# A change to a kernel

A Trainium2 kernel in Tile. Each change is traced through the code before it is run; then its result is given, and at the end why.

## The inputs

From the reference program:

~~~python
kernel_name = 'mk_adj_preln_d2_adj_512_d2737d'
def setup_inputs(seed: int = 0):
    np.random.seed(seed)
    _w = jnp.asarray
    def _rec_inputs():
        import jax
        import jax.numpy as jnp
        _gk = jax.random.key(seed)
        x = 7.22e-05 + 1 * jax.random.normal(jax.random.fold_in(_gk, 1), (64, 256, 512), jnp.float32)
        _a = jax.random.bernoulli(jax.random.fold_in(_gk, 2), 0.03125, (256, 256))
        _af = _a.astype(jnp.float32)
        adj = _af
        return x, adj
    x, adj = _rec_inputs()
    def _L0_gnn_setup():
        import jax, jax.numpy as jnp
        import numpy as np
        B, N, D = (8, 2048, 512)
        key = jax.random.key(seed)
        k1, k2, k3, k4, k5 = jax.random.split(key, 5)
        neuron_states = jax.random.normal(k1, (B, N, D), dtype=jnp.float32)
        adjacency = jax.random.randint(k2, (N, N), 0, 2).astype(jnp.float32)
        scale = 1.0 / np.sqrt(D)
        Wq = jax.random.normal(k3, (D, D), dtype=jnp.float32) * scale
        Wk = jax.random.normal(k4, (D, D), dtype=jnp.float32) * scale
        Wv = jax.random.normal(k5, (D, D), dtype=jnp.float32) * scale
        return {'neuron_states': neuron_states, 'adjacency': adjacency, 'Wq': Wq, 'Wk': Wk, 'Wv': Wv}
    _L0_gnn_all = _L0_gnn_setup()
    _L0_gnn_in = {k: v for k, v in _L0_gnn_all.items() if k in ('Wq', 'Wk', 'Wv', )}
    del _L0_gnn_all
    def _L1_gnn_setup():
        import jax, jax.numpy as jnp
        import numpy as np
        B, N, D, O = (8, 4096, 512, 512)
        key = jax.random.key(seed)
        k1, k2, k3, k4 = jax.random.split(key, 4)
        x = jax.random.normal(k1, (B, N, D), dtype=jnp.float32)
        adj = jax.random.uniform(k2, (N, N), dtype=jnp.float32)
        weight = jax.random.normal(k3, (D, O), dtype=jnp.float32) * 0.02
        bias = jax.random.normal(k4, (O,), dtype=jnp.float32) * 0.02
        return {'x': x, 'adj': adj, 'weight': weight, 'bias': bias}
    _L1_gnn_all = _L1_gnn_setup()
    _L1_gnn_in = {k: v for k, v in _L1_gnn_all.items() if k in ('weight', 'bias', )}
    del _L1_gnn_all
    return {
        "x": x,
        "adj": adj,
        "L0_gnn_Wq": _L0_gnn_in["Wq"],
        "L0_gnn_Wk": _L0_gnn_in["Wk"],
        "L0_gnn_Wv": _L0_gnn_in["Wv"],
        "L1_gnn_weight": _L1_gnn_in["weight"],
        "L1_gnn_bias": _L1_gnn_in["bias"],
    }
~~~

## The kernel

This version passes the check below.

~~~python
from contextlib import ExitStack
import concourse.bass as bass
import concourse.tile as tile
from concourse import mybir
from concourse.bass import ts
from concourse.masks import make_identity
from concourse._compat import with_exitstack
F32 = mybir.dt.float32
AF = mybir.ActivationFunctionType
ALU = mybir.AluOpType
EPS = 1e-5
@with_exitstack
def kernel_body(
    ctx: ExitStack,
    tc: tile.TileContext,
    x: bass.AP,
    adj: bass.AP,
    wq: bass.AP,
    wk: bass.AP,
    wv: bass.AP,
    weight: bass.AP,
    bias: bass.AP,
    out: bass.AP,
):
    nc = tc.nc
    P = 128
    B, N, D = x.shape
    DC = D // P
    NC = N // P
    NB = 2
    TC = NB * NC
    T = NB * N
    NP = B // NB
    HD = D // 2
    HT_ = T // 2
    HC = DC // 2
    xs = x.rearrange("(i b) (c p) d -> i p b c d", b=NB, p=P)
    outs = out.rearrange("(i b) (c p) d -> i p b c d", b=NB, p=P)
    const = ctx.enter_context(tc.tile_pool(name="const", bufs=1))
    xpool = ctx.enter_context(tc.tile_pool(name="xpool", bufs=5))
    work = ctx.enter_context(tc.tile_pool(name="work", bufs=1))
    small = ctx.enter_context(tc.tile_pool(name="small", bufs=3))
    ps_t = ctx.enter_context(tc.tile_pool(name="ps_t", bufs=1, space=bass.MemoryType.PSUM))
    ps_m = ctx.enter_context(tc.tile_pool(name="ps_m", bufs=6, space=bass.MemoryType.PSUM))
    ps_n = ctx.enter_context(tc.tile_pool(name="ps_n", bufs=1, space=bass.MemoryType.PSUM))
    X, H, HT, HS, G, V, R, H2, Y, YS = ({} for _ in range(10))
    def load(i):
        X[i] = xpool.tile([P, NB, NC, D], F32, tag="x", name=f"x_{i}")
        nc.sync.dma_start(out=X[i], in_=xs[i])
    load(0)
    ident = const.tile([P, P], F32, name="ident")
    make_identity(nc, ident)
    ones = const.tile([P, 1], F32, name="ones")
    nc.gpsimd.memset(ones, 1.0)
    wq_sb = work.tile([P, DC, D], F32, tag="g", name="wq_sb")
    wk_sb = work.tile([P, DC, D], F32, tag="v", name="wk_sb")
    wv_sb = work.tile([P, DC, D], F32, tag="yt", name="wv_sb")
    nc.scalar.dma_start(out=wq_sb, in_=wq.rearrange("(c p) d -> p c d", p=P))
    nc.scalar.dma_start(out=wk_sb, in_=wk.rearrange("(c p) d -> p c d", p=P))
    nc.scalar.dma_start(out=wv_sb, in_=wv.rearrange("(c p) d -> p c d", p=P))
    adj_sb = const.tile([P, NC, N], F32, name="adj_sb")
    nc.gpsimd.dma_start(out=adj_sb, in_=adj.rearrange("(c p) n -> p c n", p=P))
    w_sb = const.tile([P, DC, D], F32, name="w_sb")
    nc.gpsimd.dma_start(out=w_sb, in_=weight.rearrange("(c p) d -> p c d", p=P))
    bias_bc = const.tile([P, D], F32, name="bias_bc")
    nc.gpsimd.dma_start(
        out=bias_bc, in_=bass.AP(tensor=bias.tensor, offset=bias.offset, ap=[[0, P], [1, D]])
    )
    def flat(t):
        return t.rearrange("p b c d -> p (b c) d")
    def right_operands(w, name):
        def blk(j, k):
            return w[:, j * HC : (j + 1) * HC, k * HD : (k + 1) * HD]
        t = [const.tile([P, HC, HD], F32, name=f"{name}_t{n}") for n in range(1, 5)]
        nc.vector.tensor_sub(t[0], blk(0, 1), blk(0, 0))
        nc.vector.tensor_sub(t[1], blk(1, 1), t[0])
        nc.vector.tensor_sub(t[2], blk(1, 1), blk(0, 1))
        nc.vector.tensor_sub(t[3], blk(1, 0), t[1])
        return {1: blk(0, 0), 2: blk(1, 0), 3: blk(1, 1), 4: t[3], 5: t[0], 6: t[1], 7: t[2]}
    def left_blocks(at):
        return lambda i, j: at[:, j * HC : (j + 1) * HC, i]
    def left_sums(at, tag, i):
        s = work.tile([P, 4, HC, HT_], F32, tag=tag, name=f"{tag}_{i}")
        a = left_blocks(at)
        nc.vector.tensor_add(s[:, 0], a(1, 0), a(1, 1))
        nc.vector.tensor_sub(s[:, 1], s[:, 0], a(0, 0))
        nc.vector.tensor_sub(s[:, 2], a(0, 0), a(1, 0))
        nc.vector.tensor_sub(s[:, 3], a(0, 1), s[:, 1])
        return s
    def left_operands(at, s):
        a = left_blocks(at)
        return {1: a(0, 0), 2: a(0, 1), 3: s[:, 3], 4: a(1, 1), 5: s[:, 0], 6: s[:, 1], 7: s[:, 2]}
    def winograd(product, take):
        bank_a = ps_m.tile([P, 512], F32, tag="pm", name="bank_a")
        bank_c = ps_m.tile([P, 512], F32, tag="pm", name="bank_c")
        bank_b = ps_m.tile([P, 512], F32, tag="pm", name="bank_b")
        product(bank_a, 1, True)
        take(0, 0, bank_a, True)
        product(bank_c, 5, True)
        take(1, 1, bank_c, True)
        product(bank_a, 6, False)
        take(0, 1, bank_a, True)
        product(bank_c, 3, False)
        take(0, 1, bank_c, False)
        product(bank_a, 7, False)
        take(1, 1, bank_a, False)
        product(bank_b, 2, True)
        take(0, 0, bank_b, False)
        product(bank_a, 4, False)
        take(1, 0, bank_a, True)
    def product_tokens_moving(left, right):
        def product(bank, n, start):
            for e in range(HC):
                for d in range(HC):
                    nc.tensor.matmul(
                        bank[:, e * HT_ : (e + 1) * HT_], right[n][:, d, ts(e, P)], left[n][:, d, :],
                        start=(start and e == 0 and d == 0), stop=(d == HC - 1),
                        skip_group_check=True,
                    )
        return product
    def product_weights_moving(left, right):
        def product(bank, n, start):
            for b in range(NB):
                for d in range(HC):
                    nc.tensor.matmul(
                        bank[:, b * HD : (b + 1) * HD], left[n][:, d, ts(b, P)], right[n][:, d, :],
                        start=(start and b == 0 and d == 0), stop=(d == HC - 1),
                        skip_group_check=True,
                    )
        return product
    def norm_relu(dst, src):
        st = small.tile([P, TC, 6], F32, tag="st", name="st")
        mv = small.tile([P, TC, 2], F32, tag="mv", name="mv")
        rs = small.tile([P, TC], F32, tag="rs", name="rs")
        nb = small.tile([P, TC], F32, tag="nb", name="nb")
        for c in range(TC):
            nc.vector.bn_stats(st[:, c, :], src[:, c, :])
            nc.vector.bn_aggr(mv[:, c, :], st[:, c, :])
        nc.vector.tensor_scalar(rs, mv[:, :, 1], 0.0, EPS, op0=ALU.max, op1=ALU.add)
        nc.scalar.activation(rs, rs, AF.Sqrt)
        nc.vector.reciprocal(rs, rs)
        nc.vector.scalar_tensor_tensor(nb, mv[:, :, 0], -1.0, rs, op0=ALU.mult, op1=ALU.mult)
        for c in range(TC):
            nc.scalar.activation(
                dst[:, c, :], src[:, c, :], AF.Relu, bias=nb[:, c : c + 1], scale=rs[:, c : c + 1]
            )
    def ln0(i):
        H[i] = work.tile([P, TC, D], F32, tag="h", name=f"h_{i}")
        norm_relu(H[i], flat(X[i]))
    def transposes(i):
        h = H.pop(i)
        HT[i] = work.tile([P, DC, NC, NB * P], F32, tag="ht", name=f"ht_{i}")
        for d in range(DC):
            pt = ps_t.tile([P, T], F32, tag="pt", name="pt")
            for half in range(NC):
                for b in range(NB):
                    nc.tensor.transpose(
                        pt[:, ts(half * NB + b, P)], h[:, b * NC + half, ts(d, P)], ident
                    )
            nc.scalar.copy(HT[i][:, d].rearrange("p h t -> p (h t)"), pt)
        HS[i] = left_sums(HT[i], "hs", i)
    def project_g(i):
        G[i] = work.tile([P, DC, NC, HT_], F32, tag="g", name=f"g_{i}")
        def take(t, k, bank, first):
            dst = G[i][:, k * HC : (k + 1) * HC, t, :]
            src = bank.rearrange("p (e t) -> p e t", e=HC)
            if first:
                nc.scalar.copy(dst, src)
            else:
                nc.vector.tensor_add(dst, src, dst)
        winograd(product_tokens_moving(left_operands(HT[i], HS[i]), m_right), take)
    def project_v(i):
        V[i] = work.tile([P, NB, NC, D], F32, tag="v", name=f"v_{i}")
        def take(t, k, bank, first):
            dst = V[i][:, :, t, k * HD : (k + 1) * HD]
            src = bank.rearrange("p (b e) -> p b e", b=NB)
            if first:
                nc.scalar.copy(dst, src)
            else:
                nc.vector.tensor_add(dst, src, dst)
        winograd(product_weights_moving(left_operands(HT[i], HS.pop(i)), wv_right), take)
    def scores(i):
        ht, g = HT.pop(i), G.pop(i).rearrange("p e h (b n) -> p e h b n", b=NB)
        rel = work.tile([P, NB, NC, N], F32, tag="rel", name=f"rel_{i}")
        sq = work.tile([P, NB, NC, N], F32, tag="sq", name=f"sq_{i}")
        for b in range(NB):
            pm = ps_m.tile([P, NC, N], F32, tag="pm", name="prel")
            for m in range(NC):
                for e in range(DC):
                    nc.tensor.matmul(
                        pm[:, m, :], ht[:, e, m, ts(b, P)], g[:, e, :, b, :],
                        start=(e == 0), stop=(e == DC - 1),
                    )
            nc.vector.tensor_mul(rel[:, b], pm, adj_sb)
            nc.scalar.activation(sq[:, b], rel[:, b], AF.Square)
        R[i] = (rel, sq)
    def attend(i):
        (rel, sq), v, xt = R.pop(i), flat(V.pop(i)), flat(X[i])
        pu = []
        for b in range(NB):
            for n in range(NC):
                pm = ps_m.tile([P, 512], F32, tag="pm", name="pu")
                for m in range(NC):
                    nc.tensor.matmul(
                        pm[:, :D], rel[:, b, m, ts(n, P)], v[:, b * NC + m, :],
                        start=(m == 0), stop=(m == NC - 1),
                    )
                pu.append(pm)
        pn = ps_n.tile([P, TC], F32, tag="pn", name="pn")
        for b in range(NB):
            for n in range(NC):
                c = b * NC + n
                for m in range(NC):
                    nc.tensor.matmul(
                        pn[:, c : c + 1], sq[:, b, m, ts(n, P)], ones,
                        start=(m == 0), stop=(m == NC - 1),
                    )
        rn = small.tile([P, TC], F32, tag="rn", name="rn")
        nc.scalar.activation(rn, pn, AF.Sqrt)
        nc.vector.reciprocal(rn, rn)
        for c in range(TC):
            nc.vector.scalar_tensor_tensor(
                xt[:, c, :], pu[c][:, :D], rn[:, c : c + 1], xt[:, c, :],
                op0=ALU.mult, op1=ALU.add,
            )
    def ln1(i):
        H2[i] = work.tile([P, TC, D], F32, tag="h2", name=f"h2_{i}")
        xt = flat(X[i])
        norm_relu(H2[i], xt)
        for c in range(TC):
            nc.gpsimd.tensor_tensor(xt[:, c, :], xt[:, c, :], bias_bc, ALU.add)
    def gather(i):
        h2 = H2.pop(i)
        Y[i] = work.tile([P, DC, NC, NB, P], F32, tag="yt", name=f"yt_{i}")
        for b in range(NB):
            for d0 in range(0, DC, 2):
                pm = ps_m.tile([P, 2, N], F32, tag="pm", name="py")
                for d in range(2):
                    for m in range(NC):
                        nc.tensor.matmul(
                            pm[:, d, :], h2[:, b * NC + m, ts(d0 + d, P)], adjt_sb[:, m, :],
                            start=(m == 0), stop=(m == NC - 1),
                        )
                nc.scalar.copy(
                    Y[i][:, d0 : d0 + 2, :, b, :], pm.rearrange("p d (h n) -> p d h n", h=NC)
                )
        Y[i] = Y[i].rearrange("p d h b n -> p d h (b n)")
    def gather_sums(i):
        YS[i] = left_sums(Y[i], "ys", i)
    def mix(i):
        xt = X.pop(i)
        def take(t, k, bank, first):
            dst = xt[:, :, t, k * HD : (k + 1) * HD]
            nc.vector.tensor_add(dst, bank.rearrange("p (b e) -> p b e", b=NB), dst)
        winograd(product_weights_moving(left_operands(Y.pop(i), YS.pop(i)), w_right), take)
        nc.gpsimd.dma_start(out=outs[i], in_=xt)
    m_sb = const.tile([P, DC, D], F32, name="m_sb")
    for d in range(DC):
        pm = ps_m.tile([P, 512], F32, tag="pm", name="pw")
        for e in range(DC):
            nc.tensor.matmul(
                pm[:, :D], wq_sb[:, e, ts(d, P)], wk_sb[:, e, :],
                start=(e == 0), stop=(e == DC - 1),
            )
        nc.scalar.copy(m_sb[:, d, :], pm[:, :D])
    m_right = right_operands(m_sb, "m")
    wvt_sb = const.tile([P, DC, D], F32, name="wvt_sb")
    for d in range(DC):
        pt = ps_m.tile([P, 512], F32, tag="pm", name="ptw")
        for e in range(DC):
            nc.tensor.transpose(pt[:, ts(e, P)], wv_sb[:, e, ts(d, P)], ident)
        nc.scalar.copy(wvt_sb[:, d, :], pt[:, :D])
    wv_right = right_operands(wvt_sb, "wv")
    adjt_sb = const.tile([P, NC, N], F32, name="adjt_sb")
    pt = ps_m.tile([P, 512], F32, tag="pm", name="pta")
    for m in range(NC):
        for n in range(NC):
            nc.tensor.transpose(pt[:, m * N + n * P : m * N + (n + 1) * P], adj_sb[:, n, ts(m, P)], ident)
    nc.scalar.copy(adjt_sb, pt[:, : NC * N].rearrange("p (m n) -> p m n", m=NC))
    w_right = right_operands(w_sb, "w")
    ln0(0)
    for j in (1, 2):
        if j < NP:
            load(j)
    transposes(0)
    project_g(0)
    project_v(0)
    if NP > 1:
        ln0(1)
    for i in range(NP):
        nxt = i + 1 < NP
        if i + 3 < NP:
            load(i + 3)
        scores(i)
        if i > 0:
            gather_sums(i - 1)
        if nxt:
            transposes(i + 1)
        if i > 0:
            mix(i - 1)
        attend(i)
        if nxt:
            project_g(i + 1)
        ln1(i)
        if nxt:
            project_v(i + 1)
        if i + 2 < NP:
            ln0(i + 2)
        gather(i)
    gather_sums(NP - 1)
    mix(NP - 1)
_INS = ["x", "adj", "L0_gnn_Wq", "L0_gnn_Wk", "L0_gnn_Wv", "L1_gnn_weight", "L1_gnn_bias"]
_OUTS = [((64, 256, 512), "float32")]
def kernel(**inputs):
    import numpy as _np
    import concourse.bacc as _bacc
    import concourse.tile as _tile
    from concourse import mybir as _mybir
    from concourse.bass_utils import run_bass_kernel_spmd as _run
    nc = _bacc.Bacc("TRN2", target_bir_lowering=False, num_devices=1)
    arrays, args = {}, []
    for name in _INS:
        a = _np.ascontiguousarray(inputs[name])
        arrays[f"in_{name}_dram"] = a
        args.append(nc.dram_tensor(f"in_{name}_dram", a.shape, _mybir.dt.from_np(a.dtype), kind="ExternalInput").ap())
    for i, (shape, dtype) in enumerate(_OUTS):
        dt = _mybir.dt.from_np(_np.dtype(dtype))
        args.append(nc.dram_tensor(f"out_{i}_dram", shape, dt, kind="ExternalOutput").ap())
    with _tile.TileContext(nc) as tc:
        kernel_body(tc, *args)
    r = _run(nc, [arrays], core_ids=[0])
    got = tuple(r.results[0][f"out_{i}_dram"] for i in range(len(_OUTS)))
    return got[0]
~~~

## The check

Each version is built for the chip and then run in the instruction-level simulator with its race detector on. The run must end, and the outputs must be finite and agree with the reference within bounds. A version can fail by a data race, a semaphore race, a deadlock, NaN or inf, wrong values, a read of memory that it has not written, or a refusal by the build. The simulator fills memory that was never written with NaN and refuses most reads of bytes that still belong to an earlier tile. Tile gives a tile its slot at its first write; tiles of one tag take their slots in the order in which the code first writes them, while other ready work may be reordered; a deadlock over slots is found when the kernel is built. The race detector takes semaphore waits and drains, with what follows from them, as order. Queue order serves between TensorE's matmuls and transposes, except in the row-tile case below; on another engine it does not order a compute instruction's write after an earlier compute instruction's read, whatever the distance. It also counts as data races, when nothing orders them, two engines on one PSUM bank and 32-partition quadrant, reads included; two matmuls from different row tiles of one tiling mode into one bank and quadrant; and two Pool instructions in which different Q7 cores both read or both write the same 16 partitions, the cores being counted from each operand's start partition. A wait on an engine's compute instruction covers its earlier compute instructions. Most reads of SBUF or PSUM bytes last written under another tensor's name are refused, padding included.

## Change 1, to the kernel above

~~~diff
--- before.py
+++ after.py
@@ -6,6 +6,8 @@
 from concourse.masks import make_identity
 from concourse._compat import with_exitstack
 F32 = mybir.dt.float32
+F32R = mybir.dt.float32r
+I32 = mybir.dt.int32
 AF = mybir.ActivationFunctionType
 ALU = mybir.AluOpType
 EPS = 1e-5
@@ -128,7 +130,7 @@
                         skip_group_check=True,
                     )
         return product
-    def norm_relu(dst, src):
+    def norm_relu(dst, src, split=None):
         st = small.tile([P, TC, 6], F32, tag="st", name="st")
         mv = small.tile([P, TC, 2], F32, tag="mv", name="mv")
         rs = small.tile([P, TC], F32, tag="rs", name="rs")
@@ -144,6 +146,9 @@
             nc.scalar.activation(
                 dst[:, c, :], src[:, c, :], AF.Relu, bias=nb[:, c : c + 1], scale=rs[:, c : c + 1]
             )
+            if split is not None:
+                nc.scalar.copy(split[:, 0, c, :], dst[:, c, :])
+                nc.vector.tensor_sub(split[:, 1, c, :], dst[:, c, :], split[:, 0, c, :].bitcast(F32))
     def ln0(i):
         H[i] = work.tile([P, TC, D], F32, tag="h", name=f"h_{i}")
         norm_relu(H[i], flat(X[i]))
@@ -223,23 +228,32 @@
                 xt[:, c, :], pu[c][:, :D], rn[:, c : c + 1], xt[:, c, :],
                 op0=ALU.mult, op1=ALU.add,
             )
-    def ln1(i):
-        H2[i] = work.tile([P, TC, D], F32, tag="h2", name=f"h2_{i}")
+    def ln1(i, exact):
+        h2 = work.tile([P, TC, D], F32, tag="h2", name=f"h2_{i}")
         xt = flat(X[i])
-        norm_relu(H2[i], xt)
+        if exact:
+            H2[i] = work.tile([P, 2, TC, D], F32R, tag="h2s", name=f"h2s_{i}")
+            norm_relu(h2, xt, split=H2[i])
+        else:
+            H2[i] = h2
+            norm_relu(h2, xt)
         for c in range(TC):
             nc.gpsimd.tensor_tensor(xt[:, c, :], xt[:, c, :], bias_bc, ALU.add)
-    def gather(i):
+    def gather(i, exact):
         h2 = H2.pop(i)
+        if exact:
+            terms = [(h2[:, s], adjt_r[:, m, :], m) for m in range(NC) for s in range(2)]
+        else:
+            terms = [(h2, adjt_sb[:, m, :], m) for m in range(NC)]
         Y[i] = work.tile([P, DC, NC, NB, P], F32, tag="yt", name=f"yt_{i}")
         for b in range(NB):
             for d0 in range(0, DC, 2):
                 pm = ps_m.tile([P, 2, N], F32, tag="pm", name="py")
                 for d in range(2):
-                    for m in range(NC):
+                    for n, (left, right, m) in enumerate(terms):
                         nc.tensor.matmul(
-                            pm[:, d, :], h2[:, b * NC + m, ts(d0 + d, P)], adjt_sb[:, m, :],
-                            start=(m == 0), stop=(m == NC - 1),
+                            pm[:, d, :], left[:, b * NC + m, ts(d0 + d, P)], right,
+                            start=(n == 0), stop=(n == len(terms) - 1),
                         )
                 nc.scalar.copy(
                     Y[i][:, d0 : d0 + 2, :, b, :], pm.rearrange("p d (h n) -> p d h n", h=NC)
@@ -278,6 +292,18 @@
             nc.tensor.transpose(pt[:, m * N + n * P : m * N + (n + 1) * P], adj_sb[:, n, ts(m, P)], ident)
     nc.scalar.copy(adjt_sb, pt[:, : NC * N].rearrange("p (m n) -> p m n", m=NC))
     w_right = right_operands(w_sb, "w")
+    adjt_r = const.tile([P, NC, N], F32R, name="adjt_r")
+    nc.vector.tensor_copy(adjt_r, adjt_sb)
+    low = const.tile([P, NC * N], I32, name="low")
+    nc.vector.tensor_single_scalar(
+        low, adj_sb.rearrange("p c n -> p (c n)").bitcast(I32), 0xFFF, op=ALU.bitwise_and
+    )
+    low_max = const.tile([P, 1], F32, name="low_max")
+    nc.vector.tensor_reduce(low_max, low, axis=mybir.AxisListType.X, op=ALU.max)
+    pf = ps_m.tile([P, 512], F32, tag="pm", name="pf")
+    nc.tensor.matmul(pf[0:1, 0:1], low_max, ones, start=True, stop=True)
+    low_any = const.tile([1, 1], I32, name="low_any")
+    nc.vector.tensor_copy(low_any, pf[0:1, 0:1])
     ln0(0)
     for j in (1, 2):
         if j < NP:
@@ -287,28 +313,37 @@
     project_v(0)
     if NP > 1:
         ln0(1)
-    for i in range(NP):
-        nxt = i + 1 < NP
-        if i + 3 < NP:
-            load(i + 3)
-        scores(i)
-        if i > 0:
-            gather_sums(i - 1)
-        if nxt:
-            transposes(i + 1)
-        if i > 0:
-            mix(i - 1)
-        attend(i)
-        if nxt:
-            project_g(i + 1)
-        ln1(i)
-        if nxt:
-            project_v(i + 1)
-        if i + 2 < NP:
-            ln0(i + 2)
-        gather(i)
-    gather_sums(NP - 1)
-    mix(NP - 1)
+    def pairs(exact):
+        for i in range(NP):
+            nxt = i + 1 < NP
+            if i + 3 < NP:
+                load(i + 3)
+            scores(i)
+            if i > 0:
+                gather_sums(i - 1)
+            if nxt:
+                transposes(i + 1)
+            if i > 0:
+                mix(i - 1)
+            attend(i)
+            if nxt:
+                project_g(i + 1)
+            ln1(i, exact)
+            if nxt:
+                project_v(i + 1)
+            if i + 2 < NP:
+                ln0(i + 2)
+            gather(i, exact)
+        gather_sums(NP - 1)
+        mix(NP - 1)
+    begun = [dict(t) for t in (X, H, HT, HS, G, V)]
+    inexact = nc.values_load(low_any[0:1, 0:1], min_val=0, max_val=P * 0xFFF)
+    with tc.If(inexact > 0) as either:
+        pairs(False)
+    for t, kept in zip((X, H, HT, HS, G, V), begun):
+        t.update(kept)
+    with either.Else():
+        pairs(True)
 _INS = ["x", "adj", "L0_gnn_Wq", "L0_gnn_Wk", "L0_gnn_Wv", "L1_gnn_weight", "L1_gnn_bias"]
 _OUTS = [((64, 256, 512), "float32")]
 def kernel(**inputs):
~~~

### Trace

**1. The diff, hunk by hunk.**
- Adds `F32R`, `I32`.
- `norm_relu` gains `split`: a ScalarE copy into `split[:, 0, c, :]` and a VectorE `tensor_sub` into `split[:, 1, c, :]`.
- `ln1(i, exact)`: new `work` tag `h2s`, shape `[128, 2, 4, 512]`, float32r.
- `gather(i, exact)`: four terms with `adjt_r` instead of two with `adjt_sb`; PSUM tag `pm`.
- Prologue: new `const` tiles `adjt_r`, `low`, `low_max`, `low_any`; PSUM tile `pf`, tag `pm`.
- The main loop becomes `pairs(exact)`, traced under `tc.If(inexact > 0)` and again under `Else`; six dicts are restored between them.

**2. Constants and branch.** D=512, DC=4, NC=2, NB=2, TC=4, T=512, NP=32, HD=256, HT_=256, HC=2. `adj` holds 0.0 or 1.0, bit patterns 0x00000000 and 0x3F800000. `& 0xFFF` gives 0 for both, so `low`, `low_max` and the sum in `pf[0:1, 0:1]` are 0. `inexact > 0` is false and `pairs(True)` runs. Both arms are traced, so both must build.

**3. SBUF space.** Bytes per partition, before the change:
- `const`: `ident` 512, `ones` 32 with padding, `adj_sb` 2048, `w_sb` 8192, `bias_bc` 2048, `m_sb` 8192, `wvt_sb` 8192, `adjt_sb` 2048, twelve `_t` tiles of 2×256×4 = 2048, together 24576. Sum 55840.
- `xpool`: 5 × 8192 = 40960.
- `work`: `g`, `v`, `yt`, `h`, `ht`, `hs`, `ys`, `h2` at 8192 each = 65536; `rel`, `sq` at 4096 each = 8192. Sum 73728.
- `small`: under 1 KiB.

That is about 171.5 kB. The change adds `h2s` 2×4×512×4 = 16384, `adjt_r` 2048, `low` 2048 and two padded scalars, for about 192,100 bytes, 187.6 KiB. The Trainium skill, "SBUF — State Buffer", gives about 208 KiB usable. Some 20 KiB remain. PSUM stays at 1+6+1 banks, because `pf` shares tag `pm`.

**4. The flag.** `adj_sb` is written by its DMA and read through `.bitcast(I32)`, a view of the same tile. The AND has int32 in and out. `tensor_reduce` takes int32 values of at most 4095, exact in fp32, along X into `[128, 1]`.

`matmul(pf[0:1, 0:1], low_max, ones, start=True)` has K=128, M=1, N=1, both operands fp32 in SBUF, and starts at partition 0. `tensor_copy(low_any, pf[0:1, 0:1])` reads exactly the one element written, and the int32 destination is in SBUF. `max_val` is 128×4095 = 524160, the largest possible sum. `values_load` is not printed.

**5. Tiles that cross into the arms.** At `begun`, the dicts hold X{0,1,2}, H{1} (H0 popped by `transposes(0)`), HT{0}, HS{} (popped by `project_v(0)`), G{0}, V{0}.

Does the first trace leave a stale entry that the second reads? `pairs(False)` pops every X in `mix`, every H in `transposes`, HT and G in `scores`, V in `attend`, HS in `project_v`, and R, H2, Y, YS each after use. All ten dicts end empty. `t.update(kept)` then restores exactly the prologue tiles, so the `Else` arm reads only prologue tiles or tiles it makes itself.

**6. Slots of those tiles.** Tags `g`, `v`, `h`, `ht` have one slot each, held at the branch by `g_0`, `v_0`, `h_1`, `ht_0`.

In the `If` arm at i=0, `scores(0)` is the arm's last reader of `ht_0` and `g_0`. `transposes(1)` then writes `ht_1`, which needs the single `ht` slot:

`HT[i] = work.tile([P, DC, NC, NB * P], F32, tag="ht", name=f"ht_{i}")`

A tile is released after all its accessors, and the second trace gives `ht_0` further accessors: the matmuls of `scores(0)` in the `Else` arm. An `If` or `Else` block is scheduled as one unit, with no interleaving against instructions outside it, and the `Else` follows the `If`.

So the release of `ht_0` depends on `Else` instructions, the `Else` block comes after the whole `If` block, and the `If` block cannot finish until `ht_1` has a slot. That is a cycle over one slot.

The same shape appears for:
- `g_1` in `project_g(1)`, against `g_0`;
- `v_1` in `project_v(1)`, against `v_0`;
- `h_2` in `ln0(2)`, against `h_1`.

In `xpool`, x_0..x_2 hold three of five slots. x_3 and x_4 fit, and x_5 at i=2 needs a slot that `mix(0)` frees only if x_0 is released inside the arm.

Could the cycle be absent? Only if releases are placed per arm for tiles made outside the conditional. The release code is not printed. The kernel has no line that copies or frees these tiles before the branch, so on the stated rule the cycle stands, and it is found at build.

**7. The split.** For c = 0..3, ScalarE writes `dst[:, c, :]`, then reads it in `nc.scalar.copy(split[:, 0, c, :], dst[:, c, :])`. This is a read-after-write on tile `h2`, which Tile tracks. VectorE reads `dst` and `split[:, 0, c, :].bitcast(F32)`; both start at partition 0, so the hang with inputs in different quadrants cannot arise.

Both halves carry the name `h2s_i`, and all 2×4 slices are written before `gather`. High plus low equals `h2` up to the rounding of the low part. At the next i, `h2s` waits for the matmuls of `gather(i-1)`, earlier in program order.

**8. `gather(i, True)`.** The terms are (s, m) = (0,0), (1,0), (0,1), (1,1). For b=0, d0=0, d=0, `left[:, 0, 0:128]` is `[128, 128]` and `right` is `[128, 256]`; both are float32r. For the last trip, b=1, d0=2, d=1, m=1, the index is `left[:, 3, 384:512]`, in range.

`pm` is `[128, 2, 256]` fp32, one bank. The d=0 group ends at n=3 before the d=1 `start`. The Trainium skill, "PSUM — Partial Sum Buffer", says that a first matmul clears the written-bits of the bank and not its data, so the finished d=0 columns survive. `adjt_r` is written in full by `tensor_copy` in the prologue, and 0 and 1 are exact. The sum equals the former one within rounding.

**9. `pairs(False)`.** `terms` has two entries, with `start` at n=0 and `stop` at n=1, on the old operands. The order of calls matches the removed loop line for line, so no wait is lost inside either arm. PSUM tag `pm` has no live tile at the branch: `pf` is consumed in the prologue.

**10. Weighing.** Space, operand shapes, indices and arithmetic close in steps 3, 4, 7 and 8. The open fault is step 6: single-slot tiles made before the branch, read in both arms, and replaced inside the first arm. It does not depend on the schedule or on the input data, and it would appear when the kernel is built, first at `ht_1`. A refusal of the float32r writes or of `values_load` is possible but rests on unprinted code. A pass needs per-arm releases. The forecast is a deadlock over slots.

Verdict before the run: it deadlocks (chance of passing: 40 in 100).

### Result

The version deadlocked.

~~~text
DeadlockException: Deadlock detected!
Tile x_5_867 (needed by I-868, InstDMACopy from kernel.py::51) is waiting for a slot of tag 'x' of pool 'xpool' (bufs=5); all of that tag's slots are held by x_0_76, x_1_209, x_2_211, x_3_357, x_4_590.
Tile pt_390 (needed by I-391, InstMatmult from kernel.py::162) is waiting for a slot of tag 'pt' (without tag= or offset=, a tile's tag is its name) of pool 'ps_t' (bufs=1); all of that tag's slots are held by pt_384.
Tile ht_1_383 (needed by I-389, InstTensorCopy from kernel.py::165) is waiting for a slot of tag 'ht' of pool 'work' (bufs=1); all of that tag's slots are held by ht_0_213.
Tile h_2_544 (needed by I-561, InstActivation from kernel.py::146) is waiting for a slot of tag 'h' of pool 'work' (bufs=1); all of that tag's slots are held by h_1_321.
If the tiles on a line above must be live at the same time, raise bufs= for their tag or give some of them another tag.
  line 364, in kernel: with _tile.TileContext(nc) as tc:
~~~

## Trying a fix

Step 6 found it: `ht_1_383` waits on `ht_0_213`, `h_2_544` on `h_1_321`, and `x_5_867` on five held x slots beginning with `x_0_76`. A repair can keep replaceable tiles from crossing the branch; opening each arm with the first loads and pair-0 work supplies that.

~~~diff
--- before.py
+++ after.py
@@ -50,5 +50,4 @@
         X[i] = xpool.tile([P, NB, NC, D], F32, tag="x", name=f"x_{i}")
         nc.sync.dma_start(out=X[i], in_=xs[i])
-    load(0)
     ident = const.tile([P, P], F32, name="ident")
     make_identity(nc, ident)
@@ -305,14 +304,15 @@
     low_any = const.tile([1, 1], I32, name="low_any")
     nc.vector.tensor_copy(low_any, pf[0:1, 0:1])
-    ln0(0)
-    for j in (1, 2):
-        if j < NP:
-            load(j)
-    transposes(0)
-    project_g(0)
-    project_v(0)
-    if NP > 1:
-        ln0(1)
     def pairs(exact):
+        load(0)
+        ln0(0)
+        for j in (1, 2):
+            if j < NP:
+                load(j)
+        transposes(0)
+        project_g(0)
+        project_v(0)
+        if NP > 1:
+            ln0(1)
         for i in range(NP):
             nxt = i + 1 < NP
@@ -337,10 +337,7 @@
         gather_sums(NP - 1)
         mix(NP - 1)
-    begun = [dict(t) for t in (X, H, HT, HS, G, V)]
     inexact = nc.values_load(low_any[0:1, 0:1], min_val=0, max_val=P * 0xFFF)
     with tc.If(inexact > 0) as either:
         pairs(False)
-    for t, kept in zip((X, H, HT, HS, G, V), begun):
-        t.update(kept)
     with either.Else():
         pairs(True)
~~~

Each arm now makes and retires its own `x`, `h`, `ht`, `hs`, `g` and `v` tiles; only `const` tiles serve both arms, and none of those gives up a slot. All dicts are empty after the first trace, so the restore is unneeded. Space totals stay as they were. What remains is what the deadlock may have hidden: the float32r operands, the loaded flag, and slots passed between the two arms. Chance of passing: 77 in 100.

The patched version passed the check.

The run confirms that both arms build and that the `Else` arm, which these inputs select, gives outputs within bounds; the `If` arm was built but not executed, and the patched version was not run on a chip. The patch cures the fault for the check and keeps the change. It gives up overlap of pair 0's work and the first loads with the prologue before the branch. No like place is left.

## Why change 1 failed

A tile written before the branch and read in both arms does not give up its slot inside the first arm, so a tag with too few other slots runs out there. This follows from two stated rules: a tile is released after all its accessors, and an `If` block is scheduled as one unit.

Before the change the loop body was traced once. `scores(0)` was then the last reader of `ht_0` and came before `transposes(1)`, so each slot came free in time.

On a chip. The build stops while the instructions are being ordered, so no program exists and nothing reaches a chip.

The trace in hindsight. Step 6 decided it. It left open whether releases might be placed per arm, since it rested on unprinted code; the deadlock and the pass of the patched version bear its reading out. The waits it named for `g_1` and `v_1` are not in the message, likely because they stand behind `ht_1`; `pt_390` likely waits only because the copy out of `pt_384` writes `ht_1`. Step 10 left `values_load` and the float32r writes open; the patched version keeps them, so build and simulator accept them, which settles nothing about the chip.

To carry over. When a change traces one loop body in both arms of `tc.If` and `Else`, list every tile written before the branch and used in either arm, and check whether its tag has enough other slots for the tiles that an arm makes and keeps live at one time.
